# A change to a kernel

A Trainium2 kernel in raw Bass. Each change is traced through the code before it is run; then its result is given, and at the end why.

## The inputs

From the reference program:

~~~python
kernel_name = 'mk_adaln_d1_jaxref_r4_3e44fa'
_drawn_inputs = setup_inputs
def setup_inputs(seed: int=0):
    np.random.seed(seed)
    _w = jnp.asarray
    def _L0_attn_setup():
        import jax, jax.numpy as jnp
        import numpy as np
        DIM = 256
        HEADS = 16
        HEAD_DIM = DIM // HEADS
        ROPE_BASE = 500000.0
        SCALE = HEAD_DIM ** (-0.5)
        def _rope_cos_sin(T, dtype=jnp.float32):
            inv_freq = 1.0 / ROPE_BASE ** (jnp.arange(0, HEAD_DIM, 2, dtype=jnp.float32) / HEAD_DIM)
            t = jnp.arange(T, dtype=jnp.float32)
            freqs = t[:, None] * inv_freq[None, :]
            emb = jnp.concatenate([freqs, freqs], axis=-1)
            return (jnp.cos(emb).astype(dtype), jnp.sin(emb).astype(dtype))
        def _rotate_half(x):
            x1, x2 = jnp.split(x, 2, axis=-1)
            return jnp.concatenate([-x2, x1], axis=-1)
        def _apply_rope(x, cos, sin):
            return x * cos + _rotate_half(x) * sin
        key = jax.random.key(seed)
        k1, k2, k3 = jax.random.split(key, 3)
        B, T = (4, 1024)
        x = jax.random.normal(k1, (B, T, DIM), dtype=jnp.float32)
        W_qkv = jax.random.normal(k2, (DIM, 3 * DIM), dtype=jnp.float32) * DIM ** (-0.5)
        W_out = jax.random.normal(k3, (DIM, DIM), dtype=jnp.float32) * DIM ** (-0.5)
        return {'x': x, 'W_qkv': W_qkv, 'W_out': W_out}
    _L0_attn_in = _L0_attn_setup()
    def _L0_ffn_setup():
        import jax, jax.numpy as jnp
        import numpy as np
        E = 8
        K = 2
        CF = 1.25
        key = jax.random.key(seed)
        kx, kr, kg, ku, kd = jax.random.split(key, 5)
        D, F = (256, 1024)
        x = jax.random.normal(kx, (4, 512, D), dtype=jnp.float32)
        router_w = 0.02 * jax.random.normal(kr, (E, D), dtype=jnp.float32)
        wg = jax.random.normal(kg, (E, D, F), dtype=jnp.float32) / np.sqrt(D)
        wu = jax.random.normal(ku, (E, D, F), dtype=jnp.float32) / np.sqrt(D)
        wd = jax.random.normal(kd, (E, F, D), dtype=jnp.float32) / np.sqrt(F)
        return {'x': x, 'router_w': router_w, 'wg': wg, 'wu': wu, 'wd': wd}
    _L0_ffn_in = _L0_ffn_setup()
    _L0_c = _w((lambda *s: np.random.randn(*s).astype(np.float32) * 0.05)(2, 256))
    _L0_wmod = _w((lambda *s: np.random.randn(*s).astype(np.float32) * 0.05)(256, 6 * 256) * 256 ** (-0.5))
    _d = {'L0_attn_x': _L0_attn_in['x'], 'L0_attn_W_qkv': _L0_attn_in['W_qkv'], 'L0_attn_W_out': _L0_attn_in['W_out'], 'L0_ffn_router_w': _L0_ffn_in['router_w'], 'L0_ffn_wg': _L0_ffn_in['wg'], 'L0_ffn_wu': _L0_ffn_in['wu'], 'L0_ffn_wd': _L0_ffn_in['wd'], 'L0_c': _L0_c, 'L0_wmod': _L0_wmod}
    _x0 = _d['L0_attn_x']
    _d['L0_attn_x'] = jax.random.normal(jax.random.fold_in(jax.random.key(seed), 1), (2, 2048, 256), dtype=_x0.dtype)
    del _x0
    return _d
def setup_inputs(seed=0):
    import zlib
    import numpy as np
    out = dict(_drawn_inputs(seed))
    spreads = {}
    factors = {'L0_attn_W_qkv': 7.195, 'L0_attn_W_out': 6.558}
    for name, (base, spread) in spreads.items():
        noise = np.random.default_rng([zlib.crc32(name.encode()), seed]).standard_normal(out[name].shape)
        drawn = base * np.exp(spread * noise) if base else spread * noise
        out[name] = jnp.asarray(drawn.astype(out[name].dtype))
    for name, factor in factors.items():
        out[name] = (out[name] * factor).astype(out[name].dtype)
    return out
~~~

## The kernel

This version passes the check below. Parts that the changes do not touch are left out, as marked.

~~~python
from contextlib import ExitStack
import concourse.bass as bass
from concourse import mybir
P = 128
F32, F32R = mybir.dt.float32, mybir.dt.float32r
BF16, I32, U32 = mybir.dt.bfloat16, mybir.dt.int32, mybir.dt.uint32
ALU = mybir.AluOpType
ACT = mybir.ActivationFunctionType
AX = mybir.AxisListType.X
AXY = mybir.AxisListType.XY
B, T, D = 2, 2048, 256
H, HD = 16, 16
HALF = HD // 2
N = B * T
NT = N // P
TB = NT // B
KC = D // P
HC = H // KC
E, TOPK, F = 8, 2, 1024
CAP = int(1.25 * N / E)
CT = CAP // P
ROW_GROUPS = ((0, 1), (2,), (3, 4))
XG = len(ROW_GROUPS)
FC = F // P
HCAP = CAP // 2
PARTS = ((0, 3), (3, CT))
WIDE = 3 * P
LAST = CT - 3
WEIGHT_LOADS = 2 * KC + 1
WU = 5 * P + P
LAG = TB + 2
GATE_STEP = 5
Q_SCALE = float(HD) ** -0.5
LN_EPS, DEN_EPS, TOPW_EPS, GATE_MIN = 1e-5, 1e-6, 1e-6, 0.25
TOP_BIT = 29
PLACES = ((0, 1), (1, E))
GROUPS = ((0, TB), (TB, NT - 8), (NT - 8, NT))
CHOICE = 9
DIGITS = (TOP_BIT + 1) // 2
HIGH = 8
LOW_BITS = 2 * (DIGITS - HIGH)
NV = 2
XF = 4
ROWS = 32
ROW_BITS = 5
BLOCKS = CAP // ROWS
Q = P // ROWS
BAND = NV * BLOCKS
class Step:
    def __init__(self, k, j, rep):
        self.k, self.j, self.rep = k, j, rep
    def t(self, off):
        return self.k * 2 + (self.j + off)
    def par(self, off):
        return (self.j + off) % 2
    def half(self, off):
        return self.k + (self.j + off) // 2
def wait(eng, sem, value):
    if isinstance(value, int) and value <= 0:
        return
    assert isinstance(value, int) or bass.sinput_min_value(value) > 0
    eng.wait_ge(sem, value)
def wait_apart(eng, sem, value, apart):
    wait(eng, sem, value)
    eng.sem_inc(apart, 1)
def steps(eng, emit, segments):
    for lo, hi, looped in segments:
        if looped:
            with eng.Fori(lo // 2, hi // 2) as k:
                emit(Step(k, 0, lo))
                emit(Step(k, 1, lo + 1))
        else:
            for s in range(lo, hi):
                emit(Step(s // 2, s % 2, s))
ATT = [(-3, NT + TB + 7, False)]
def spared(s):
    return 2 <= s.rep < TB
FIRST_CHOICE = NT + 4
SECOND_CHOICE = NT + LAG - 6
EX_STEPS = (FIRST_CHOICE + 1, SECOND_CHOICE + 1)
def alone(s):
    return s.rep >= NT + 2
def stages(s):
    r = s.rep
    u = r - LAG
    on = lambda t: 0 <= t < NT
    return dict(xload=on(r + 4), stats=on(r + 3), norm=on(r + 2), trh=on(r + 1), qkv=on(r), feat=on(r - 1), kv=on(r - 2), qstore=on(r - 3),
                qload=on(u + 1), xrload=on(u), att=on(u), proj=on(u - 1), scale2=on(u - 2), second=on(u - 3),
                trx2=on(u - 2), logit=on(u - 3), h2st=on(u - 4))
def build_program(nc, x, w_qkv, w_out, router, wg, wu, wd, c, wmod, rope, consts, out):
    xt = x.rearrange("b (n p) d -> (b n) p d", p=P)
    out_rows = out.rearrange("b t d -> (b t) d")
    out_t = out_rows.rearrange("(n p) d -> n p d", p=P)
    h2_rows = nc.dram_tensor("h2_rows", (N, 2 * D + E), F32, kind="Internal").ap()
    h2_t = h2_rows[:, 0:D].rearrange("(n p) d -> n p d", p=P)
    gate_t = h2_rows[:, D:2 * D].rearrange("(b n p) d -> b p n d", b=B, p=P)
    w_t = h2_rows[:, 2 * D:].rearrange("(n p) e -> p n e", p=P)
    q_store = nc.dram_tensor("q_store", (NT, P, D), F32, kind="Internal").ap()
    mod_store = nc.dram_tensor("mod_store", (B, 4, D), F32, kind="Internal").ap()
    with ExitStack() as ctx:
        def sb(name, shape, dt=F32):
            return ctx.enter_context(nc.sbuf_tensor(name, shape, dt))
        def sem(name):
            return ctx.enter_context(nc.semaphore(name))
        bank = [ctx.enter_context(nc.psum_tensor(f"bank{i}", [P, 512], F32)) for i in range(8)]
        const_sb = sb("const_sb", [P, 3 * P + HC + E])
        ident = const_sb[:, 0:P]
        blk = const_sb[:, P:2 * P + HC]
        sel_e = const_sb[:, 2 * P + HC:2 * P + HC + E]
        same_f = const_sb[:, 2 * P + HC + E:]
        same_e = sb("same_e", [P, P], BF16)
        own_q, same_r = sb("own_q", [P, Q], BF16), sb("same_r", [P, P], BF16)
# ... lines 113 to 115 left out
        before, zeros_b = sb("before", [P, P], BF16), sb("zeros_b", [P, P], BF16)
# ... lines 117 to 161 left out
        facts = sb("facts", [P, NT, NV, BLOCKS], BF16)
        g_idx = [sb(f"g_idx{i}", [P, CT], I32) for i in range(2)]
        s_idx = [sb(f"s_idx{i}", [P, CT], I32) for i in range(2)]
        w_slot = [sb(f"w_slot{i}", [P, CT]) for i in range(2)]
        w_raw = sb("w_raw", [P, FC, WU])
        w_h, w_l = sb("w_h", [P, FC, WU], F32R), sb("w_l", [P, FC, WU], F32R)
        own = ExitStack()
        def sa(name, shape, dt=F32):
            return own.enter_context(nc.sbuf_tensor(name, shape, dt))
# ... lines 171 to 208 left out
        pre = sb("pre", [P, 2, E, NT])
        xg = [sb(f"xg{i}", [P, CT, 2 * D + E]) for i in range(2)]
        xT_h = [sb(f"xT_h{i}", [P, KC, CAP], F32R) for i in range(2)]
        xT_l = [sb(f"xT_l{i}", [P, KC, CAP], F32R) for i in range(2)]
# ... lines 213 to 215 left out
        hid_l = [sb(f"hid_l{i}", [P, CAP], F32R) for i in range(2)]
        yo = sb("yo", [P, CT, D])
        qk_ps = bank[0][:, :]
        v_ps = bank[1][:, 0:D]
# ... lines 220 to 223 left out
        def lg_ps(s, t):
            return bank[t % 2][:, 0:E] if alone(s) else bank[2][:, KC * (P + HC):KC * (P + HC) + E]
# ... lines 226 to 232 left out
        def kept_at(j):
            return (j // 2) % 2 * LAST * P if j >= FC else 0
        def last_y(a):
            return (bank[4][:, 0:D], bank[4][:, D:2 * D], bank[5][:, 0:D], bank[6][:, 0:D], bank[7][:, 0:D])[a]
# ... lines 237 to 248 left out
        tr_q, qT_d, kv_d, kvb_d, kvb_link = (sem(n) for n in ("tr_q", "qT_d", "kv_d", "kvb_d", "kvb_link"))
        o_d, dmax, drec, att_d = sem("o_d"), sem("dmax"), sem("drec"), sem("att_d")
        tr_o, oT_d, y_d, x2_d = sem("tr_o"), sem("oT_d"), sem("y_d"), sem("x2_d")
        bn2, ag2, stat2, pow2, scale2 = (sem(n) for n in ("bn2", "ag2", "stat2", "pow2", "scale2"))
        norm2, pm2, h2_d = sem("norm2"), sem("pm2"), sem("h2_d")
        tr_x2, x2T_d, lg_d, lgc = sem("tr_x2"), sem("x2T_d"), sem("lg_d"), sem("lgc")
        max_d, pick_d, choice_d, ex_d = sem("max_d"), sem("pick_d"), sem("choice_d"), sem("ex_d")
        row_d, colr_d, colr_z, sumr_d, router_d = (sem(n) for n in ("row_d", "colr_d", "colr_z", "sumr_d", "router_d"))
        r_dve, r_act, r_pe = sem("r_dve"), sem("r_act"), sem("r_pe")
        cnt_d, cnta_d, tot_d, won_d, cand_d, val_d = (sem(n) for n in ("cnt_d", "cnta_d", "tot_d", "won_d", "cand_d", "val_d"))
        pre_d = sem("pre_d")
        in_d, tn_d, ri_d = sem("in_d"), sem("tn_d"), sem("ri_d")
        band_d, diag_d, place_d, spot_d = (sem(n) for n in ("band_d", "diag_d", "place_d", "spot_d"))
        facts_d, look_d, idx_d = (sem(n) for n in ("facts_d", "look_d", "idx_d"))
        raw_a, raw_b, sp_h, sp_l = (sem(n) for n in ("raw_a", "raw_b", "sp_h", "sp_l"))
        ga_d = [sem(f"ga_d{g}") for g in range(XG)]
        trx_d, xh_d, xl_d = sem("trx_d"), sem("xh_d"), sem("xl_d")
        gu_d, silu_d, hid_d, hh_d, hl_d, dn_d = (sem(n) for n in ("gu_d", "silu_d", "hid_d", "hh_d", "hl_d", "dn_d"))
        y_tile, y_last, ws_d = sem("y_tile"), sem("y_last"), sem("ws_d")
        st_gate, st_w, ym_d, sc_d = sem("st_gate"), sem("st_w"), sem("ym_d"), sem("sc_d")
        apart = sem("apart")
        wm = wmod.rearrange("(c p) n -> p c n", p=P)
        wq = w_qkv.rearrange("(c p) n -> p c n", p=P)
        block = ctx.enter_context(nc.Block())
        @block.sync
        def _(sp):
            sp.dma_start(c_sb[:, :], c).then_inc(ld_c, 16)
            sp.dma_start(x_in[0][:, :], xt[0]).then_inc(ld_x[0], 16)
            sp.dma_start(x_in[1][:, :], xt[1]).then_inc(ld_x[1], 16)
            rope_t = rope.rearrange("(n p) d -> p n d", p=P)
            sp.dma_start(rope_sb[:, 0:2, :], rope_t[:, 0:2, :]).then_inc(ld_const, 16)
            def load_weights(e, lo, done, parts=range(WEIGHT_LOADS)):
                hi = lo + FC // 2
                for part in parts:
                    if part < 2 * KC:
                        w, at, k = (wg, wu)[part // KC], (0, 2 * P)[part // KC], part % KC
                        src = w[e, k * P:(k + 1) * P, :].rearrange("p (f n) -> p f n", n=P)[:, lo:hi, :]
                        dst = w_raw[:, lo:hi, at + k * P:at + (k + 1) * P]
                    else:
                        src = wd[e].rearrange("(f p) n -> p f n", p=P)[:, lo:hi, :]
                        dst = w_raw[:, lo:hi, 4 * P:]
                    sp.dma_start(dst, src).then_inc(done, 16)
            def step(s):
# ... lines 292 to 301 left out
                if on["h2st"]:
                    o = -LAG - 4
                    wait(sp, h2_d, s.t(o + 1))
                    sp.dma_start(h2_t[s.t(o)], h2[s.par(o)][:, :]).then_inc(st_h2[s.par(o)], 16)
                if on["scale2"]:
                    o = -LAG - 2
# ... lines 308 to 341 left out
            for b in range(B):
                sp.dma_start(gate_t[b], mod_all[:, b, 3, :].unsqueeze(1).to_broadcast([P, TB, D])).then_inc(st_gate, 16)
            sp.wait_ge(r_dve, 3)
            sp.dma_start(w_t, wgt[:, :, :]).then_inc(st_w, 16)
            sp.wait_ge(sp_h, 4)
            sp.wait_ge(sp_l, 4)
            sp.wait_ge(trx_d, XG)
            load_weights(1, 0, raw_a)
            def expert(e, last):
                if last >= 1:
                    return
                wait(sp, sp_h, e * FC + FC)
                wait(sp, sp_l, e * FC + FC)
                wait(sp, trx_d, (e + 1) * XG + 1)
                load_weights(e + 1, FC // 2, raw_b)
                if last == 0:
                    wait(sp, sp_h, e * FC + FC + FC // 2)
                    wait(sp, sp_l, e * FC + FC + FC // 2)
                    load_weights(e + 2, 0, raw_a)
# ... lines 361 to 363 left out
            expert(E - 2, 0.5)
            sp.wait_ge(sc_d, E * CT * 16 + 16)
        @block.gpsimd
        def _(pool):
# ... lines 368 to 438 left out
                if on["qkv"]:
                    wait(pool, rope_m, s.t(1))
                    wait(pool, feat_d, s.t(-1))
                    nc.gpsimd.tensor_tensor(rot[s.par(0)][:, :], rot_a[:, :], rot_b[:, :], ALU.add).then_inc(rope_d, 1)
                if s.rep == 2:
                    pool.dma_start(pad[:, :], rope[0:1, 0:HALF]).then_inc(sc_d, 16)
                if s.rep == 4:
                    pool.wait_ge(pe_pre, 3)
                    nc.gpsimd.memset(reset[:, :, :], 1.0).then_inc(plink_s, 1)
                    pool.wait_ge(plink_s, 14)
                    nc.gpsimd.memset(reset[:, :, 0:1], 0.0).then_inc(plink_s, 1)
            steps(pool, step, ATT)
            def gather(e, par):
                for a in range(CT):
                    nc.gpsimd.indirect_dma_start(
                        out=xg[par][:, a, :], out_offset=None, in_=h2_rows,
                        in_offset=bass.IndirectOffsetOnAxis(ap=g_idx[par][:, a:a + 1], axis=0))\
                        .then_inc(ga_d[next(g for g, t in enumerate(ROW_GROUPS) if a in t)], 16)
            def scatter(e, par):
                wait_apart(pool, sc_d, e * CT * 16 + 16, apart)
                for a in range(CT):
                    wait_apart(pool, ym_d, e * CT + a + 1, apart)
                    nc.gpsimd.indirect_dma_start(
                        out=out_rows, out_offset=bass.IndirectOffsetOnAxis(ap=s_idx[par][:, a:a + 1], axis=0),
                        in_=yo[:, a, :], in_offset=None, compute_op=ALU.add).then_inc(sc_d, 16)
            for i in range(2):
                pool.wait_ge(st_h2[i], NT // 2 * 16)
            for i in range(3):
                pool.wait_ge(st_x2[i], len(range(i, NT, 3)) * 16)
            pool.wait_ge(st_gate, B * 16)
            pool.wait_ge(st_w, 16)
            pool.wait_ge(idx_d, 1)
            gather(0, 0)
            pool.wait_ge(idx_d, 2)
            gather(1, 1)
            def expert(e, par):
                wait_apart(pool, ym_d, e * CT, apart)
                wait_apart(pool, idx_d, e + 2, apart)
                gather(e + 1, 1 - par)
                scatter(e - 1, 1 - par)
# ... lines 479 to 484 left out
        def _(act):
# ... lines 486 to 493 left out
            def exp_logits(g):
                lo, hi = GROUPS[g]
                act.wait_ge(r_act, g + 1)
                nc.scalar.activation(ex[:, lo:hi, :], over[:, lo:hi, :], ACT.Exp).then_inc(ex_d, 1)
            def copy_v(s):
                wait(act, qkv_done, s.t(1))
                wait(act, kv_d, s.t(-1))
                if s.rep < 2:
                    act.wait_ge(plink_s, 6)
                nc.scalar.copy(vx[s.par(0)][:, :, 0:P], v_ps.rearrange("p (c n) -> p c n", c=KC)).then_inc(v_done, 1)
# ... lines 504 to 552 left out
                def copy_x2(o):
                    wait(act, tr_x2, s.t(o + 1))
                    wait(act, lg_d, s.t(o))
                    nc.scalar.copy(x2T[:, :], x2T_ps).then_inc(x2T_d, 1)
# ... lines 557 to 582 left out
            def split_high(e, f, count, implied=False):
                raw = raw_a if f < FC // 2 else raw_b
                wait(act, raw, (e + 1) * WEIGHT_LOADS * 16)
                if not implied:
                    wait(act, dn_d, count - FC + 1)
                nc.scalar.copy(w_h[:, f, :], w_raw[:, f, :]).then_inc(sp_h, 1)
            for f in range(FC - 2):
                split_high(0, f, f)
            def x_high(e, par, g, bk=7):
                at, n = ROW_GROUPS[g][0] * P, len(ROW_GROUPS[g]) * P
                wait(act, trx_d, e * XG + g + 1)
                nc.scalar.copy(xT_h[par][:, :, at:at + n],
                               bank[bk][:, 0:2 * n].rearrange("p (c n) -> p c n", c=KC)).then_inc(xh_d, 1)
            def opening_silu(j):
                act.wait_ge(gu_d, j + 1)
                if j >= 2:
                    act.wait_ge(hid_d, j - 1)
                nc.scalar.activation(act_g[j % 2][:, 0:HCAP], bank[2 * (j % 2)][:, 0:HCAP], ACT.Silu).then_inc(silu_d, 1)
            def opening_high(j):
                f, h = j % 2, j // 2
                act.wait_ge(hid_d, j + 1)
                nc.scalar.copy(hid_h[f][:, h * HCAP:(h + 1) * HCAP], hid[f][:, 0:HCAP]).then_inc(hh_d, 1)
# ... lines 605 to 617 left out
            def expert(e, par, first=False):
                xf = XF
                for f in range(2 if first else 0, FC):
                    for h in range(2):
                        i = e * 2 * FC + 2 * f + h
                        wait(act, gu_d, i + 1)
                        wait(act, hid_d, i - 1)
                        nc.scalar.activation(act_g[h][:, 0:HCAP], bank[2 * h][:, 0:HCAP], ACT.Silu).then_inc(silu_d, 1)
                        wait(act, hid_d, i + 1)
                        wait(act, dn_d, e * FC + f - 1)
                        nc.scalar.copy(hid_h[f % 2][:, h * HCAP:(h + 1) * HCAP], hid[h][:, 0:HCAP]).then_inc(hh_d, 1)
                    if xf <= f < xf + XG:
                        x_high(e + 1, 1 - par, f - xf)
                    if f < 2:
                        split_high(e, FC - 2 + f, e * FC + FC - 2 + f, implied=True)
                    else:
                        split_high(e + 1, f - 2, e * FC + FC + f - 2)
# ... lines 635 to 653 left out
        def _(dve):
            chain = [0]
            def link(ins):
                chain[0] += 1
                ins.then_inc(link_s, 1)
                dve.wait_ge(link_s, chain[0])
            V = nc.vector
            dve.wait_ge(pe_pre, 1)
            V.tensor_copy(cT[:, :, :], bank[0][:, 0:KC * B].rearrange("p (c b) -> p c b", c=KC)).then_inc(dve_pre, 1)
            def mod_cols():
                dve.wait_ge(pe_pre, 2)
                V.tensor_copy(mod_col[:, 0, :, :], bank[1][:, 0:KC * B].rearrange("p (c b) -> p c b", c=KC))\
                    .then_inc(dve_pre, 1)
                V.tensor_scalar(mod_col[:, 1, :, :], bank[1][:, KC * B:2 * KC * B].rearrange("p (c b) -> p c b", c=KC),
                                1.0, None, ALU.add).then_inc(dve_pre, 1)
            def w_low(i):
                sl = slice(i * D, (i + 1) * D)
                dve.wait_ge(act_pre, 2 + i)
                return V.tensor_tensor(wqkv_l[:, :, sl], wqkv_sb[:, :, sl], wqkv_h[:, :, sl].bitcast(F32), ALU.subtract)
            def mod_rows(part):
                g_ps = (row_ps[0][:, 0:D], row_ps[1][:, D:])
                if part == 0:
                    dve.wait_ge(pe_pre, 3)
                    V.tensor_copy(routerT[:, :, :], bank[6][:, 0:KC * E].rearrange("p (c e) -> p c e", c=KC))
                    V.tensor_copy(mod_row[:, 1, :], row_ps[0][:, D:]).then_inc(row_d, 1)
                    V.tensor_scalar(mod_row[:, 2, :], row_ps[1][:, 0:D], 1.0, None, ALU.add).then_inc(row_d, 1)
                    dve.wait_ge(ld_blk, 16)
                    V.tensor_copy(same_e[:, :], same_f)
                    V.tensor_scalar(same_n[:, :], same_f, -0.5, None, ALU.mult)
                    return
                i = (part - 1) % 2
# ... lines 685 to 695 left out
            def router_products():
                dve.wait_ge(colr_d, 1)
                V.tensor_tensor(col_r[:, :, :, :], routerT[:, :, :].unsqueeze(2).to_broadcast([P, KC, 2 * B, E]),
                                colr_ps.unsqueeze(3).to_broadcast([P, KC, 2 * B, E]), ALU.mult).then_inc(colr_z, 1)
            def router_centred():
                dve.wait_ge(sumr_d, 1)
                V.scalar_tensor_tensor(router_c[:, :, :], sumr_ps[:, 0:B * E].unsqueeze(1).to_broadcast([P, KC, B * E]), -1.0 / D,
                                       col_r[:, :, 0:B, :].rearrange("p k j e -> p k (j e)"), ALU.mult, ALU.add)\
                    .then_inc(router_d, 1)
                V.tensor_copy(router_0[:, :], sumr_ps[:, B * E:]).then_inc(router_d, 1)
            def gate_wout(b):
                dve.wait_ge(ld_ga, B * 16)
                V.tensor_tensor(wout_g[b][:, :, :], wout_sb[:, :, :],
                                mod_all[:, b, 0, :].unsqueeze(1).to_broadcast([P, KC, D]), ALU.mult).then_inc(dve_pre, 1)
            def variance(st, mv, bn, ag, count):
                wait_apart(dve, bn, count, apart)
                V.bn_aggr(mv[:, :], st[:, :]).then_inc(ag, 1)
            def finish_stats(mv, nm, ve, ag, done, count):
                dve.wait_ge(ag, count)
                V.tensor_scalar(nm[:, :], mv[:, 0:1], -1.0, None, ALU.mult)
                V.tensor_scalar(ve[:, :], mv[:, 1:2], LN_EPS, None, ALU.add).then_inc(done, 1)
            def first_stats(s):
                wait(dve, ld_x[s.par(3)], (s.half(3) + 1) * 16)
                V.bn_stats(st1[:, :], x_in[s.par(3)][:, :]).then_inc(bn1, 1)
            def variance2(s, o):
                variance(st2, mv2, bn2, ag2, s.t(o + 1))
                wait(dve, scale2, s.t(o - 1))
                finish_stats(mv2, nm2[s.par(o)], ve2[s.par(o)], ag2, stat2, s.t(o + 1))
            def between(s):
                return stages(s)["qkv"] and stages(s)["scale2"]
            TT, RED = V.tensor_tensor, V.tensor_reduce
            def state(b):
                dve.wait_ge(kv_d, (b + 1) * TB)
                V.tensor_tensor(kvb[b][:, :, 0:P], kv_ps[:, :, 0:P],
                                blk[:, 0:P].unsqueeze(1).to_broadcast([P, KC, P]), ALU.mult)
                V.tensor_tensor(kvb[b][:, :, P:], kv_ps[:, :, P:P + 1].to_broadcast([P, KC, HC]),
                                blk[:, P:].unsqueeze(1).to_broadcast([P, KC, HC]), ALU.mult).then_inc(kvb_d, 1)
            def finish_logits(s):
                t = s.t(-LAG - 3)
                b = t // TB
                dve.wait_ge(lg_d, t + 1)
                dve.wait_ge(pow2, t + 1)
                V.scalar_tensor_tensor(logits[:, t, :], lg_ps(s, t), rs2[:, t:t + 1], router_0[:, b * E:(b + 1) * E],
                                       ALU.mult, ALU.add).then_inc(lgc, 1)
            def pick_values(t):
                dve.wait_ge(lgc, t + 1)
                V.max(ranked[:, t, :], logits[:, t, :]).then_inc(max_d, 1)
            def pick_places(t):
                dve.wait_ge(max_d, t + 1)
                V.max_index(place_of[:, t, :], ranked[:, t, :], logits[:, t, :]).then_inc(pick_d, 1)
# ... lines 746 to 781 left out
            def step(s):
# ... lines 783 to 833 left out
                if on["att"]:
                    o = -LAG
                    wait(dve, o_d, s.t(o + 1))
                    V.tensor_scalar(den_m[:, :, :], o_ps[:, :, P:], DEN_EPS, None, ALU.max).then_inc(dmax, 1)
                    if on["logit"]:
                        finish_logits(s)
# ... lines 840 to 913 left out
            bits = bank[0][:, 0:2 * P].bitcast(I32)
            link(V.tensor_scalar(valI[:, :], bits, LOW_BITS, None, ALU.arith_shift_right))
            V.tensor_copy(val[:, :], valI[:, :]).then_inc(val_d, 1)
            dve.wait_ge(val_d, 1)
            def count_round(n):
                limits = first_cand[:, n // HIGH, :] if n in (0, HIGH) else cand[:, :]
                for d in range(2):
                    ins = V.tensor_scalar(hit[:, d, :], val[:, :], limits[:, d:d + 1], 0.0, ALU.is_ge,
                                          ALU.add, accum_out=cnt[:, d:d + 1])
                ins.then_inc(cnt_d, 1)
                V.tensor_tensor(below[:, :], limits, drop[:, n, :], ALU.subtract)
            def settle_round(n, out):
                dve.wait_ge(tot_d, n + 1)
                V.scalar_tensor_tensor(beats[:, :], bank[1][:, 0:3], float(CAP), unit[:, n:n + 1].to_broadcast([P, 3]),
                                       ALU.is_ge, ALU.mult, accum_out=won[:, :]).then_inc(won_d, 1)
                dve.wait_ge(won_d, n + 1)
                w = out.shape[1]
                V.tensor_scalar(out, below[:, 0:w], won[:, 0:1], None, ALU.add).then_inc(cand_d, 1)
                dve.wait_ge(cand_d, n + 1)
            for n in range(HIGH):
                count_round(n)
                if n == 0:
                    link(V.tensor_scalar(restI[:, :], bits, (1 << LOW_BITS) - 1, None, ALU.bitwise_and))
                if n == 1:
                    V.tensor_copy(rest_v[:, :], restI[:, :])
# ... lines 939 to 942 left out
            for n in range(HIGH, DIGITS):
                count_round(n)
                if n == HIGH:
                    link(V.tensor_copy(thr_h[:, :], cand[:, 0:1]))
                    link(V.tensor_scalar(thr_h[:, :], thr_h[:, :], LOW_BITS, None, ALU.logical_shift_left))
                settle_round(n, cand[:, :] if n < DIGITS - 1 else thr_l[:, :])
            link(TT(thr_l[:, :], thr_l[:, :], thr_h[:, :], ALU.bitwise_or))
            V.tensor_scalar(thr_sel[:, :], sel_e[:, :], thr_l[:, 0:1].bitcast(F32), None, ALU.mult).then_inc(r_dve, 1)
            dve.wait_ge(r_pe, 2)
            link(V.tensor_copy(thr_b[:, :], bank[2][:, 0:E]))
            dve.wait_ge(plink_s, 15)
            def place_masks(part):
                lo, hi = PLACES[part]
                tb = thr_b[:, lo:hi].unsqueeze(1).to_broadcast([P, NT, hi - lo])
                for k, op in enumerate((ALU.is_gt, ALU.is_equal)):
                    ins = TT(mask2[:, k, lo:hi, :].rearrange("p e n -> p n e"), wgt[:, :, lo:hi], tb, op)
                ins.then_inc(r_dve, 1)
            def place_counts(part):
# ... lines 961 to 968 left out
                link(ins)
                V.tensor_scalar(above[:, lo:hi], run[:, 0, lo:hi, NT - 1], 1.0, None, ALU.add)
                V.scalar_tensor_tensor(flat(pre[:, 0, lo:hi, :]), flat(run[:, 0, lo:hi, :]), 1.0, rel[0], ALU.add, ALU.add)
                TT(flat(pre[:, 1, lo:hi, :]), flat(run[:, 1, lo:hi, :]), rel[1], ALU.add).then_inc(pre_d, 1)
            def place_slots(part):
                lo, hi = PLACES[part]
                dve.wait_ge(pre_d, part + 1)
                above_b = above[:, lo:hi].unsqueeze(2).to_broadcast([P, hi - lo, NT])
                p0, p1 = pre[:, 0, lo:hi, :], pre[:, 1, lo:hi, :]
                link(TT(p1, p1, above_b, ALU.add))
                TT(p0, p0, mask2[:, 0, lo:hi, :], ALU.mult)
                link(TT(p1, p1, mask2[:, 1, lo:hi, :], ALU.mult))
                link(V.scalar_tensor_tensor(slot[:, lo:hi, :], p0, -1.0, p1, ALU.add, ALU.add))
            place_masks(0)
            place_counts(0)
            place_slots(0)
            def describe_blocks(e):
                sl = slot[:, e, :]
                V.tensor_scalar(block_no[:, :], sl, ROW_BITS, None, ALU.arith_shift_right).then_inc(tn_d, 1)
                dve.wait_ge(tn_d, e + 1)
                TT(in_block[:, :, :], block_no[:, :].unsqueeze(2).to_broadcast([P, NT, BLOCKS]),
                   block_id[:, :].unsqueeze(1).to_broadcast([P, NT, BLOCKS]), ALU.is_equal).then_inc(in_d, 1)
                V.scalar_tensor_tensor(row_in[:, :], block_no[:, :], -float(ROWS), sl, ALU.mult, ALU.add).then_inc(ri_d, 1)
            def describe_facts(e, part):
                sl = slice(part * NT // 2, (part + 1) * NT // 2)
                if part == 0:
                    wait(dve, look_d, e)
                    dve.wait_ge(in_d, e + 1)
                TT(facts[:, sl, :, :], vals[:, sl, :].unsqueeze(3).to_broadcast([P, NT // 2, NV, BLOCKS]),
                   in_block[:, sl, :].unsqueeze(2).to_broadcast([P, NT // 2, NV, BLOCKS]), ALU.mult)
            def describe_rows(e, part):
                if part == 0:
                    dve.wait_ge(ri_d, e + 1)
                sl = slice(part * NT // 2, (part + 1) * NT // 2)
                TT(onehot[:, sl, :], iota_s[:, 0:ROWS].unsqueeze(1).to_broadcast([P, NT // 2, ROWS]),
                   row_in[:, sl].unsqueeze(2).to_broadcast([P, NT // 2, ROWS]), ALU.is_equal).then_inc(facts_d, 1)
            def describe(e):
                describe_blocks(e)
                for part in range(2):
                    describe_facts(e, part)
                    describe_rows(e, part)
            def find_diagonal(e):
                dve.wait_ge(look_d, e + 1)
                TT(band[:, :, :], bank[7][:, 0:Q * BAND].rearrange("p (q n) -> p q n", q=Q),
                   own_q[:, :].unsqueeze(2).to_broadcast([P, Q, BAND]), ALU.mult).then_inc(band_d, 1)
                dve.wait_ge(band_d, e + 1)
                with nc.allow_low_precision(reason="seven bits of each row number are whole and exact"):
                    RED(diag[:, :], band[:, :, :].rearrange("p q n -> p n q"), AX, ALU.add).then_inc(diag_d, 1)
            def find_tokens(e, par):
                dve.wait_ge(place_d, e + 1)
                TT(spot[:, :].rearrange("p (m q) -> p m q", q=Q),
                   bank[7][:, Q * BAND:(Q + 1) * BAND].rearrange("p (m q) -> p m q", q=Q),
                   own_q[:, :].unsqueeze(1).to_broadcast([P, BAND // Q, Q]), ALU.mult).then_inc(spot_d, 1)
                dve.wait_ge(spot_d, e + 1)
                with nc.allow_low_precision(reason="row numbers under 4096 are whole and exact"):
                    RED(g_idx[par][:, :], spot[:, :].rearrange("p (v a q) -> p a v q", v=NV, q=Q), AXY, ALU.add)\
                        .then_inc(idx_d, 1)
            def find_targets(e, par):
                V.tensor_copy(s_idx[par][:, :], g_idx[par][:, :])
            def find_weights(e, par):
                dve.wait_ge(trx_d, e * XG + XG)
                V.tensor_copy(w_slot[par][:, :], xg[par][:, :, 2 * D + e]).then_inc(ws_d, 1)
            def split_low(e, f, count):
                wait(dve, sp_h, count + 1)
                V.tensor_tensor(w_l[:, f, :], w_raw[:, f, :], w_h[:, f, :].bitcast(F32), ALU.subtract).then_inc(sp_l, 1)
            describe(0)
            find_diagonal(0)
            find_tokens(0, 0)
            place_masks(1)
            for f in range(4):
                split_low(0, f, f)
            place_counts(1)
            def x_low(e, par, g, bk=7):
                at, n = ROW_GROUPS[g][0] * P, len(ROW_GROUPS[g]) * P
                wait(dve, xh_d, e * XG + g + 1)
                sl = slice(at, at + n)
                V.tensor_tensor(xT_l[par][:, :, sl], bank[bk][:, 0:2 * n].rearrange("p (c n) -> p c n", c=KC),
                                xT_h[par][:, :, sl].bitcast(F32), ALU.subtract).then_inc(xl_d, 1)
            place_slots(1)
            x_low(0, 0, 0, bk=0)
            x_low(0, 0, 1, bk=1)
            split_low(0, 4, 4)
            def weigh(e, par, lo=0, hi=CT):
                wait(dve, sc_d, e * CT * 16 + 16)
                wait(dve, ws_d, e + 1)
                for a in range(lo, hi):
                    if a == CT - 1:
                        wait(dve, dn_d, (e + 1) * FC)
                    elif a % 2 == 0:
                        wait(dve, y_tile, e * (CT // 2) + a // 2 + 1)
                    V.scalar_tensor_tensor(yo[:, a, :], bank[4 + a // 2][:, a % 2 * D:(a % 2 + 1) * D],
                                           w_slot[par][:, a:a + 1], xg[par][:, a, D:2 * D], ALU.mult, ALU.mult).then_inc(ym_d, 1)
            def opening(j):
                dve.wait_ge(silu_d, j + 1)
                if j >= 2:
                    dve.wait_ge(hh_d, j - 1)
                V.tensor_tensor(hid[j % 2][:, 0:HCAP], act_g[j % 2][:, 0:HCAP], bank[2 * (j % 2) + 1][:, 0:HCAP], ALU.mult)\
                    .then_inc(hid_d, 1)
            def opening_low(j):
                f, cols = j % 2, slice(j // 2 * HCAP, (j // 2 + 1) * HCAP)
                dve.wait_ge(hh_d, j + 1)
                V.tensor_tensor(hid_l[f][:, cols], hid[f][:, 0:HCAP], hid_h[f][:, cols].bitcast(F32), ALU.subtract)\
                    .then_inc(hl_d, 1)
            opening(0)
            describe_blocks(1)
            x_low(0, 0, 2, bk=7)
            opening_low(0)
            opening(1)
            describe_facts(1, 0)
            opening_low(1)
            opening(2)
            opening_low(2)
            opening(3)
            opening_low(3)
            describe_facts(1, 1)
            describe_rows(1, 0)
            describe_rows(1, 1)
            split_low(0, 5, 5)
            def expert(e, par, first=False, ahead=True):
                def hidden(f, h):
                    i = e * 2 * FC + 2 * f + h
                    wait(dve, silu_d, i + 1)
                    wait(dve, hh_d, i - 1)
                    V.tensor_tensor(hid[h][:, 0:HCAP], act_g[h][:, 0:HCAP], bank[2 * h + 1][:, 0:HCAP], ALU.mult)\
                        .then_inc(hid_d, 1)
                def hidden_low(f, h):
                    wait(dve, hh_d, e * 2 * FC + 2 * f + h + 1)
                    V.tensor_tensor(hid_l[f % 2][:, h * HCAP:(h + 1) * HCAP], hid[h][:, 0:HCAP],
                                    hid_h[f % 2][:, h * HCAP:(h + 1) * HCAP].bitcast(F32), ALU.subtract)\
                        .then_inc(hl_d, 1)
                def describe_ahead(f):
                    if f == 2:
                        describe_blocks(e + 2)
                    if f in (3, 4):
                        describe_facts(e + 2, f - 3)
                    if f == 5:
                        describe_rows(e + 2, 0)
                        describe_rows(e + 2, 1)
                xf = XF
                for f in range(2 if first else 0, FC):
                    hidden(f, 0)
                    if f == 2 and first:
                        split_low(0, FC - 2, FC - 2)
                    if f == 0:
                        weigh(e - 1, 1 - par, 0, 2)
                    if f == 1:
                        find_tokens(e + 1, 1 - par)
                    if ahead:
                        describe_ahead(f)
                    if f == 3:
                        find_targets(e, par)
                    hidden_low(f, 0)
                    hidden(f, 1)
                    if f == 0:
                        weigh(e - 1, 1 - par, 2)
                    if f == 3 and first:
                        find_tokens(1, 1)
                    if f == 4:
                        find_weights(e, par)
                    hidden_low(f, 1)
                    if f == 2 and first:
                        split_low(0, FC - 1, FC - 1)
                    if xf <= f < xf + XG:
                        x_low(e + 1, 1 - par, f - xf)
                    if f < 2:
                        split_low(e, FC - 2 + f, e * FC + FC - 2 + f)
                    else:
                        split_low(e + 1, f - 2, e * FC + FC + f - 2)
                    if f == 2 and first:
                        find_diagonal(1)
                    if f == FC - 1 and ahead:
                        find_diagonal(e + 2)
# ... lines 1141 to 1146 left out
            def weigh_last(e, par, a):
                V.scalar_tensor_tensor(yo[:, a, :], last_y(a), w_slot[par][:, a:a + 1], xg[par][:, a, D:2 * D],
                                       ALU.mult, ALU.mult).then_inc(ym_d, 1)
            def last_expert(e, par):
                for j in range(2 * FC):
                    lo, hi = PARTS[j // FC]
                    n, i, h = (hi - lo) * P, e * 2 * FC + j, j % 2
                    dve.wait_ge(silu_d, i + 1)
                    dve.wait_ge(hh_d, i - 1)
                    V.tensor_tensor(hid[h][:, 0:n], act_g[h][:, 0:n], bank[2 * h + 1][:, 0:n], ALU.mult).then_inc(hid_d, 1)
                    if j == 0:
                        weigh(e - 1, 1 - par)
                    if j == 3:
                        find_targets(e, par)
                    if j == 4:
                        find_weights(e, par)
                        dve.wait_ge(ws_d, e + 1)
                    dve.wait_ge(hh_d, i + 1)
                    at = kept_at(j)
                    V.tensor_tensor(hid_l[h][:, at:at + n], hid[h][:, 0:n], hid_h[h][:, at:at + n].bitcast(F32),
                                    ALU.subtract).then_inc(hl_d, 1)
                    if j < 2:
                        split_low(e, FC - 2 + j, e * FC + FC - 2 + j)
                    if j == FC + 1:
                        dve.wait_ge(sc_d, e * CT * 16 + 16)
                        dve.wait_ge(dn_d, e * FC + FC)
                        for a in range(*PARTS[0]):
                            weigh_last(e, par, a)
                for a in range(*PARTS[1]):
                    dve.wait_ge(y_last, a - PARTS[1][0] + 1)
                    weigh_last(e, par, a)
            last_expert(E - 1, (E - 1) % 2)
        @block.tensor
        def _(pe):
            MM = nc.tensor.matmul
            TR = nc.tensor.transpose
            PASSES = ((0, 0), (0, 1), (1, 0))
# ... lines 1184 to 1197 left out
            def product(out, x, w, cols):
                n = 0
                for k in range(KC):
                    for j, i in ((0, 0), (0, 1), (1, 0)):
                        ins = MM(out, x[j][:, k, :], w[i][:, k, cols], start=n == 0, stop=n == 3 * KC - 1)
                        n += 1
                return ins
            def mod_rows(i):
                pe.wait_ge(ld_rest, 64)
                for k in range(KC):
                    at = 2 * D + i * 2 * D
                    last = MM(row_ps[i], cT[:, k, :], wmod_sb[:, k, at:at + 2 * D], start=k == 0, stop=k == KC - 1)
                if i == 1:
                    for k in range(KC):
                        last = TR(bank[6][:, k * E:(k + 1) * E], router_sb[:, k * P:(k + 1) * P], ident[0:E, 0:E])
                    last.then_inc(pe_pre, 1)
            def router_columns():
                pe.wait_ge(row_d, 2)
                for k in range(KC):
                    for i in range(2):
                        last = TR(colr_ps[:, k, i * B:(i + 1) * B], mod_row[0:B, 2 - i, k * P:(k + 1) * P], ident[0:B, 0:B])
                last.then_inc(colr_d, 1)
            def router_sums():
                pe.wait_ge(colr_z, 1)
                for k in range(KC):
                    last = MM(sumr_ps, ones_f[:, :], col_r[:, k, :, :].rearrange("p j e -> p (j e)"), start=k == 0, stop=k == KC - 1)
                last.then_inc(sumr_d, 1)
            def logit_product(s):
                t = s.t(-LAG - 3)
                b = t // TB
                wait(pe, x2T_d, t + 1)
                wait(pe, lgc, t - 1 if alone(s) else t)
                for k in range(KC):
                    last = MM(lg_ps(s, t), x2T[:, k * P:(k + 1) * P], router_c[:, k, b * E:(b + 1) * E],
                              start=k == 0, stop=k == KC - 1)
                last.then_inc(lg_d, 1)
# ... lines 1234 to 1330 left out
            def keep_on(b, count):
                for _ in range(count):
                    MM(bank[b][:, :].rearrange("p (a n) -> p a n", n=P), ones_b[:, :],
                       ones_b[:, :].unsqueeze(1).to_broadcast([P, 4, P]), start=True, stop=True)
# ... lines 1335 to 1355 left out
            def count_masks(part):
                lo, hi = PLACES[part]
                for k in range(2):
                    cols = slice(k * (hi - lo) * NT, (k + 1) * (hi - lo) * NT)
                    masks = mask2[:, k, lo:hi, :].rearrange("p e n -> p (e n)")
                    MM(bank[3 + 2 * part][:, cols], before[:, :], masks, start=True, stop=True)
                    last = MM(bank[4 + 2 * part][:, cols], ones_b[:, :], masks, start=True, stop=True)
                last.then_inc(r_pe, 1)
            count_masks(0)
            def look(e):
                for n in range(0, NT, Q):
                    if n % (NT // 2) == 0:
                        wait(pe, facts_d, e * 2 + n // (NT // 2) + 1)
                    last = MM(bank[7][:, 0:Q * BAND], onehot[:, n:n + Q, :].rearrange("p n r -> p (n r)"),
                              facts[:, n:n + Q, :, :].rearrange("p n v a -> p (n v a)"), start=n == 0, stop=n == NT - Q)
                last.then_inc(look_d, 1)
            def place(e):
                wait(pe, diag_d, e + 1)
                MM(bank[7][:, Q * BAND:(Q + 1) * BAND], same_r[:, :], diag[:, :], start=True, stop=True).then_inc(place_d, 1)
            def transpose_x(e, par, g, first=False):
                tiles = ROW_GROUPS[g]
                wait(pe, ga_d[g], (e + 1) * len(tiles) * 16)
                if not first:
                    wait(pe, xl_d, e * XG + g)
                    wait(pe, idx_d, e + 1)
                for k in range(KC):
                    for j, a in enumerate(tiles):
                        at = (k * len(tiles) + j) * P
                        last = TR(bank[(0, 1, 7)[g] if first else 7][:, at:at + P], xg[par][:, a, k * P:(k + 1) * P], ident[:, :])
                last.then_inc(trx_d, 1)
            keep_on(6, 17)
            look(0)
# ... lines 1388 to 1397 left out
            def opening(j):
                f, h = j % 2, j // 2
                W, XT = (w_h, w_l), (xT_h[0], xT_l[0])
                pe.wait_ge(sp_l, f + 1)
                pe.wait_ge(xl_d, XG - 1 + h)
                if j >= 2:
                    pe.wait_ge(hid_d, j - 1)
# ... lines 1405 to 1415 left out
            def gate_up(e, par, f):
                W, XT = (w_h, w_l), (xT_h[par], xT_l[par])
                wait(pe, sp_l, e * FC + f + 1)
                for h in range(2):
                    if f == 0:
                        wait(pe, xl_d, e * XG + XG - 1 + h)
                    wait(pe, hid_d, e * 2 * FC + 2 * f + h - 1)
                    cols = slice(h * HCAP, (h + 1) * HCAP)
# ... lines 1424 to 1432 left out
            def down(e, f, pieces=2):
                wait(pe, hh_d, e * 2 * FC + 2 * f + pieces)
                wait(pe, hl_d, e * 2 * FC + 2 * f + pieces)
                if f == 0:
                    wait(pe, ym_d, e * CT)
                for a in range(CT):
                    for n, (i, j) in enumerate(PASSES):
# ... lines 1440 to 1446 left out
            def last_gate_up(e, par, j):
                W, XT = (w_h, w_l), (xT_h[par], xT_l[par])
                (lo, hi), f, h = PARTS[j // FC], j % FC, j % 2
                pe.wait_ge(sp_l, e * FC + f + 1)
                if j == 0:
                    pe.wait_ge(xl_d, e * XG + XG)
                pe.wait_ge(hid_d, e * 2 * FC + j - 1)
                for m in range(2):
# ... lines 1455 to 1461 left out
                last.then_inc(gu_d, 1)
            def last_down(e, j, tiles=None):
                (lo, hi), f, h = PARTS[j // FC], j % FC, j % 2
                pe.wait_ge(hh_d, e * 2 * FC + j + 1)
                pe.wait_ge(hl_d, e * 2 * FC + j + 1)
                if j == 0:
                    pe.wait_ge(ym_d, e * CT)
                for a in tiles or range(lo, hi):
                    for n, (i, x) in enumerate(PASSES):
# ... lines 1471 to 1478 left out
            def expert(e, par, first=False, ahead=True, then_last=False):
                xf = XF
                for f in range(2, FC):
                    gate_up(e, par, f)
                    if f == 2 and first:
                        pe.wait_ge(idx_d, 1)
                        look(1)
                    if f == 3 and first:
                        place(1)
                    if xf <= f < xf + XG and not first:
                        transpose_x(e + 1, 1 - par, f - xf)
                    down(e, f - 1)
                    if xf <= f < xf + XG and first:
                        transpose_x(e + 1, 1 - par, f - xf)
                    if f == FC - 1 and ahead:
                        wait(pe, xl_d, e * XG + 2 * XG)
                        look(e + 2)
                if then_last:
                    last_gate_up(e + 1, 1 - par, 0)
                    down(e, FC - 1)
                    return
                gate_up(e + 1, 1 - par, 0)
                down(e, FC - 1)
                if ahead:
                    place(e + 2)
                gate_up(e + 1, 1 - par, 1)
                down(e + 1, 0)
# ... lines 1506 to 1537 left out
def kernel(L0_attn_x, L0_attn_W_qkv, L0_attn_W_out, L0_ffn_router_w, L0_ffn_wg, L0_ffn_wu, L0_ffn_wd, L0_c, L0_wmod):
# ... lines 1539 to 1552 left out
    ], axis=1).astype(np.float32)
# ... lines 1554 to 1558 left out
    aps = {n: nc.dram_tensor(n, a.shape, mybir.dt.from_np(a.dtype), kind="ExternalInput").ap()
           for n, a in arrays.items()}
    out = nc.dram_tensor("out", (B, T, D), F32, kind="ExternalOutput").ap()
# ... lines 1562 to 1565 left out
~~~

## The check

Each version is built for the chip and then run in the instruction-level simulator with its race detector on. The run must end, and the outputs must be finite and agree with the reference within bounds. A version can fail by a data race, a semaphore race, a deadlock, NaN or inf, wrong values, a read of memory that it has not written, or a refusal by the build. The simulator fills memory that was never written with NaN and refuses most reads of bytes that still belong to an earlier tile.

## Change 1, to the kernel above

~~~diff
--- before.py
+++ after.py
@@ -91,10 +91,11 @@
     xt = x.rearrange("b (n p) d -> (b n) p d", p=P)
     out_rows = out.rearrange("b t d -> (b t) d")
     out_t = out_rows.rearrange("(n p) d -> n p d", p=P)
-    h2_rows = nc.dram_tensor("h2_rows", (N, 2 * D + E), F32, kind="Internal").ap()
-    h2_t = h2_rows[:, 0:D].rearrange("(n p) d -> n p d", p=P)
-    gate_t = h2_rows[:, D:2 * D].rearrange("(b n p) d -> b p n d", b=B, p=P)
-    w_t = h2_rows[:, 2 * D:].rearrange("(n p) e -> p n e", p=P)
+    h2_rows = nc.dram_tensor("h2_rows", (N, D), F32, kind="Internal").ap()
+    g_rows = nc.dram_tensor("g_rows", (N, D + E), F32, kind="Internal").ap()
+    h2_t = h2_rows.rearrange("(n p) d -> n p d", p=P)
+    gate_t = g_rows[:, 0:D].rearrange("(b n p) d -> b p n d", b=B, p=P)
+    w_t = g_rows[:, D:].rearrange("(n p) e -> p n e", p=P)
     q_store = nc.dram_tensor("q_store", (NT, P, D), F32, kind="Internal").ap()
     mod_store = nc.dram_tensor("mod_store", (B, 4, D), F32, kind="Internal").ap()
     with ExitStack() as ctx:
@@ -261,7 +262,7 @@
         band_d, diag_d, place_d, spot_d = (sem(n) for n in ("band_d", "diag_d", "place_d", "spot_d"))
         facts_d, look_d, idx_d = (sem(n) for n in ("facts_d", "look_d", "idx_d"))
         raw_a, raw_b, sp_h, sp_l = (sem(n) for n in ("raw_a", "raw_b", "sp_h", "sp_l"))
-        ga_d = [sem(f"ga_d{g}") for g in range(XG)]
+        ga_d, ga_rest = [sem(f"ga_d{g}") for g in range(XG)], sem("ga_rest")
         trx_d, xh_d, xl_d = sem("trx_d"), sem("xh_d"), sem("xl_d")
         gu_d, silu_d, hid_d, hh_d, hl_d, dn_d = (sem(n) for n in ("gu_d", "silu_d", "hid_d", "hh_d", "hl_d", "dn_d"))
         y_tile, y_last, ws_d = sem("y_tile"), sem("y_last"), sem("ws_d")
@@ -451,9 +452,13 @@
             def gather(e, par):
                 for a in range(CT):
                     nc.gpsimd.indirect_dma_start(
-                        out=xg[par][:, a, :], out_offset=None, in_=h2_rows,
+                        out=xg[par][:, a, 0:D], out_offset=None, in_=h2_rows,
                         in_offset=bass.IndirectOffsetOnAxis(ap=g_idx[par][:, a:a + 1], axis=0))\
                         .then_inc(ga_d[next(g for g, t in enumerate(ROW_GROUPS) if a in t)], 16)
+                for a in range(CT):
+                    nc.gpsimd.indirect_dma_start(
+                        out=xg[par][:, a, D:], out_offset=None, in_=g_rows,
+                        in_offset=bass.IndirectOffsetOnAxis(ap=g_idx[par][:, a:a + 1], axis=0)).then_inc(ga_rest, 16)
             def scatter(e, par):
                 wait_apart(pool, sc_d, e * CT * 16 + 16, apart)
                 for a in range(CT):
@@ -1015,6 +1020,7 @@
                 with nc.allow_low_precision(reason="seven bits of each row number are whole and exact"):
                     RED(diag[:, :], band[:, :, :].rearrange("p q n -> p n q"), AX, ALU.add).then_inc(diag_d, 1)
             def find_tokens(e, par):
+                wait(dve, ga_rest, e * CT * 16)
                 dve.wait_ge(place_d, e + 1)
                 TT(spot[:, :].rearrange("p (m q) -> p m q", q=Q),
                    bank[7][:, Q * BAND:(Q + 1) * BAND].rearrange("p (m q) -> p m q", q=Q),
@@ -1026,7 +1032,6 @@
             def find_targets(e, par):
                 V.tensor_copy(s_idx[par][:, :], g_idx[par][:, :])
             def find_weights(e, par):
-                dve.wait_ge(trx_d, e * XG + XG)
                 V.tensor_copy(w_slot[par][:, :], xg[par][:, :, 2 * D + e]).then_inc(ws_d, 1)
             def split_low(e, f, count):
                 wait(dve, sp_h, count + 1)
@@ -1044,10 +1049,9 @@
                 sl = slice(at, at + n)
                 V.tensor_tensor(xT_l[par][:, :, sl], bank[bk][:, 0:2 * n].rearrange("p (c n) -> p c n", c=KC),
                                 xT_h[par][:, :, sl].bitcast(F32), ALU.subtract).then_inc(xl_d, 1)
-            place_slots(1)
             x_low(0, 0, 0, bk=0)
             x_low(0, 0, 1, bk=1)
-            split_low(0, 4, 4)
+            place_slots(1)
             def weigh(e, par, lo=0, hi=CT):
                 wait(dve, sc_d, e * CT * 16 + 16)
                 wait(dve, ws_d, e + 1)
@@ -1083,6 +1087,7 @@
             describe_facts(1, 1)
             describe_rows(1, 0)
             describe_rows(1, 1)
+            split_low(0, 4, 4)
             split_low(0, 5, 5)
             def expert(e, par, first=False, ahead=True):
                 def hidden(f, h):
@@ -1159,6 +1164,7 @@
                     if j == 3:
                         find_targets(e, par)
                     if j == 4:
+                        dve.wait_ge(ga_rest, E * CT * 16)
                         find_weights(e, par)
                         dve.wait_ge(ws_d, e + 1)
                     dve.wait_ge(hh_d, i + 1)
~~~

### Trace

1. The hunks, in order.
 - DRAM: `h2_rows` shrinks to (N, D). The new `g_rows` is (N, D + E) and takes the gate row and the router weights. `h2_t`, `gate_t` and `w_t` are re-aimed.
 - One new semaphore, `ga_rest`.
 - `gather`: five indirect DMAs into `xg[par][:, a, 0:D]` on `ga_d`, then five into `xg[par][:, a, D:]` on `ga_rest`.
 - `find_tokens`: new wait, `ga_rest` at `e * CT * 16`.
 - `find_weights`: the `trx_d` wait is removed.
 - `place_slots(1)` moves behind two `x_low` calls, and `split_low(0, 4, 4)` leaves that place.
 - `split_low(0, 4, 4)` returns after `describe_rows(1, 1)`.
 - `last_expert`, j == 4: new wait, `ga_rest` at `E * CT * 16`.

2. Shapes. D = 256, E = 8, CT = 5. `xg` has 2D + E = 520 columns. The slice `0:D` is 256 wide, like a row of `h2_rows`. The slice `D:` is 264 wide, like a row of `g_rows`. Gate values land at 256..511, which `weigh` reads as `D:2 * D`. Weights land at 512 + e, which `find_weights` reads as `2 * D + e`. Both sources are whole tensors indexed on axis 0, so row number times row length is right for each (256 and 264).

3. Are all rows written, under the new names, before the first gather? `h2_t[s.t(o)]` covers 32 tiles of 128 rows. `gate_t[b]` covers 2 × 16 × 128 rows of columns 0:256. `w_t` covers columns 256:264. Pool waits `st_h2[i]` at 256 each, `st_gate` at 32 and `st_w` at 16 before `gather(0, 0)`. Each wait is the full total of its semaphore in the printed lines, so no byte of `g_rows` is unwritten or in flight.

4. `ga_rest` values. Each gather adds 5 × 16 = 80. `find_tokens(0, 0)` passes the plain int 0, and `wait` returns for it. `find_tokens(1, 1)`, in expert 0 at f = 3, waits 80. `find_tokens(e + 1, ...)` in expert e at f = 1 waits (e + 1) × 80: 160 for e = 1, 560 for e = 6. The last wait is 640 = 8 × 80, with gathers 0 and 1 direct and e + 1 = 2..7 from the Pool's `expert`.

5. Could a later gather's increments meet an earlier wait, given that DMAs finish out of order? `gather(1, 1)` follows `pool.wait_ge(idx_d, 2)`. The second `idx_d` increment is the last instruction of `find_tokens(1, 1)`, behind its wait for 80. In general `gather(e + 1)` waits `idx_d` at e + 2, raised only after DVE saw (e + 1) × 80. At most one gather's increments are outstanding at each wait, and every wait is for the full total. The count is unambiguous. For `ga_d`, the Pool's wait for `idx_d` also places gather e + 1 behind `x_low` of expert e, which depends on transposes that waited for gather e's groups.

6. Is there a cycle? DVE in expert 0 at f = 3 needs gather 0's second half, issued before Pool stops at `idx_d` 2. In expert e at f = 1 it needs gather e. The Pool's `expert(e - 1)` issues that after `ym_d` ≥ (e - 1) × 5, raised by `weigh(e - 2)` in DVE's expert e - 1 at f = 0, and after `idx_d` ≥ e + 1, raised at f = 1 (or f = 3 in expert 0). Both precede DVE's new wait. The scatter before it waits for products of `weigh(e - 3)`, older still. For e = 7, `gather(7)` needs `ym_d` 30 and `idx_d` 8, both raised by expert 6. No loop forms.

7. The removed `trx_d` wait gave `find_weights` its data through `ga_d`. What orders the read of `xg[par][:, :, 2 * D + e]` now? In expert 0, `find_tokens(1, 1)` at f = 3 waits 80, then f = 4 reads gather 0. In expert 3, f = 1 waits 320, then f = 4 reads gather 3. In expert 6, f = 1 waits 560, which covers gather 6. In the last expert the explicit 640 stands directly before the call. `weigh(e - 1, ..., 0, 2)` at f = 0 of expert e reads gather e - 1, already covered by the wait for e × 80 in the preceding expert.

8. The removed wait might also have protected the first half of `xg` against overwrite. Gather e + 1 writes the buffer that transposes e - 1 read. Pool waits `ym_d` at e × 5. That needs `weigh(e - 1)`, whose last tile waits `dn_d` at e × 8, from PE matmuls issued after those transposes; the Trainium skill states that PE matmuls complete in program order. DVE's `x_low` of e - 1 also ran earlier through `xh_d`, itself behind `trx_d`. The gate half is last read by that same `weigh`, and the weight columns by `find_weights`, whose `ws_d` `weigh` awaits. All are ordered.

9. Index overwrite: `find_tokens(e + 1)` rewrites `g_idx` used by gather e - 1. The new wait for (e + 1) × 80 proves the second half done. The first half is proved by transposes e - 1. `s_idx` keeps its own copy.

10. `place_slots(1)` moved. It touches only `pre`, `above`, `mask2` and `slot`, with links numbered in build order. The first reader of `slot` for expert 1 is `describe_blocks(1)`, still later. Do the two `x_low` calls now in front depend on it? They need `xh_d` 1 and 2, so transposes 0 and 1, gather 0 and `idx_d` 1, all from `slot[:, 0]`, plus whatever the PE's left-out lines await. `place_counts(1)`, which raises `pre_d`, stays ahead of them. Bank 0 and 1 reads finish before PE's `opening` through `xl_d` ≥ 2, as before. `place_counts` is partly left out, but it does not move.

11. `split_low(0, 4, 4)` later: `sp_l` still rises 4, then 5, then 6. SP needs 4 before `load_weights(1, 0, raw_a)`. The PE's `opening` needs at most 2, and `gate_up(0, ..., 2)` and f = 3 need 3 and 4. f = 4 needs 5 and comes in the expert loop. `w_raw[:, 4, :]` is overwritten only after `sp_l` reaches 8. The ACT copy of f = 4 waits for nothing from this call in the printed lines.

12. Capacity: one semaphore more; the printed ones are below the 256 on the core, of which some are reserved. DRAM total is unchanged and SBUF does not grow. The DMAs are 1024 and 1056 bytes per row, all fp32, issued from Pool, so there is no cast. Outstanding gathers grow to ten; the Trainium skill gives no ring count that this would exceed.

13. Weighing. No fault was found. The riskiest access is `find_weights` reading gathered columns without a wait of its own. It is closed by `wait(dve, ga_rest, e * CT * 16)` in `find_tokens`, always earlier on DVE, and by the 640 wait in the last expert. The remaining doubt lies in left-out lines. The forecast is a pass.

Verdict before the run: it passes the check (chance of passing: 90 in 100).

### Result

The version passed the check. It also gave the right result on a Trainium2 chip.

## Why change 1 passed

A near version failed with a semaphore race:

~~~text
SemaphoreRace: DVE (I-5216) waits for semaphore $211 ga_rest >= 80, which can be met by Pool (I-1422) (incremented it to 16), Pool (I-1425) (incremented it to 32), Pool (I-1428) (incremented it to 48), Pool (I-1431) (incremented it to 64), Pool (I-1434) (incremented it to 80) and also by Pool (I-1453) (incremented it to 96), Pool (I-1456) (incremented it to 112), Pool (I-1459) (incremented it to 128), Pool (I-1462) (incremented it to 144), Pool (I-1465) (incremented it to 160): on hardware the wait may pass after either.
~~~

From that version to this one:

~~~diff
--- before.py
+++ after.py
@@ -1021,4 +1021,5 @@
                     RED(diag[:, :], band[:, :, :].rearrange("p q n -> p n q"), AX, ALU.add).then_inc(diag_d, 1)
             def find_tokens(e, par):
+                wait(dve, ga_rest, e * CT * 16)
                 dve.wait_ge(place_d, e + 1)
                 TT(spot[:, :].rearrange("p (m q) -> p m q", q=Q),
@@ -1032,5 +1033,4 @@
                 V.tensor_copy(s_idx[par][:, :], g_idx[par][:, :])
             def find_weights(e, par):
-                wait(dve, ga_rest, (e + 1) * CT * 16)
                 V.tensor_copy(w_slot[par][:, :], xg[par][:, :, 2 * D + e]).then_inc(ws_d, 1)
             def split_low(e, f, count):
@@ -1165,4 +1165,5 @@
                         find_targets(e, par)
                     if j == 4:
+                        dve.wait_ge(ga_rest, E * CT * 16)
                         find_weights(e, par)
                         dve.wait_ge(ws_d, e + 1)
~~~

The riskiest point is `ga_rest`: one semaphore counts five 16-increments per gather, 80 in all, across every expert. DMAs on a queue do not complete in issue order, so a wait for gather e's total is sound only if gather e + 1's increments are ordered after that wait or after the increments that it counts. The Trainium skill's DMA page gives this rule: a wait on a semaphore shared by DMAs in flight can be filled by the later one. The message reports the same ambiguity.

In this version `wait(dve, ga_rest, e * CT * 16)` opens `find_tokens(e)`, ahead of the reduction that raises `idx_d`. Pool issues `gather(e)` only once `idx_d` reaches e + 1. So gather 1 starts only after DVE has seen 80. The same wait also lets `find_weights` read its columns at f = 4 without its own wait. The last expert has no `find_tokens`, so it waits for `E * CT * 16` = 640 explicitly.

The near version had `wait(dve, ga_rest, (e + 1) * CT * 16)` in `find_weights`. In expert 0, `find_tokens(1, 1)` at f = 3 had already raised `idx_d` to 2, releasing `gather(1, 1)`. The wait for 80 at f = 4 could then be met by gather 0 (16 to 80) or gather 1 (96 to 160), which are the two groups in the message. That version's behaviour on a chip was not run.

The trace in hindsight. The forecast was right. Step 5 decided it: gather e + 1 needs `idx_d` at e + 2, raised behind DVE's wait for (e + 1) × 80. Step 7 closed the data side with 80 before expert 0's read, 320 for expert 3, 560 for expert 6 and 640 in the last. Recounted, these hold, as do `ym_d` 30 and `idx_d` 8 in step 6.

Step 10 leaned on left-out PE lines and on a partly left-out `place_counts`. Step 12 took it that ten outstanding gathers exceed no ring limit. The simulator pass and the right result on the chip settle both for this program.

To carry over. When indirect gathers get one cumulative semaphore across iterations, check that the consumer's wait for iteration e stands before the increment that releases the gathers of e + 1, or that those gathers are otherwise ordered after the completion increments of e; having the wait merely before the read of the data is not enough.
